# A change to a kernel

A Trainium2 kernel in raw Bass. Each change is traced through the code before it is run; then its result is given, and at the end why.

## The inputs

From the reference program:

~~~python
kernel_name = 'mk_adaln_attn_ffn_d1_seqx_r4_0d9af4'
~~~

The reference program's inputs, by name, type and shape:

~~~text
x: float32 [8, 256, 1024]
itok_B_0_23: int32 [8]
itok_B_6_15: int32 [8]
L0_cond_W: float32 [1024, 1024]
L0_cond_b: float32 [1024]
L0_cond_lora_As: float32 [32, 1024, 16]
L0_cond_lora_Bs: float32 [32, 16, 1024]
L0_attn_W_in: float32 [4096, 1024]
L0_attn_conv_w: float32 [2048, 4]
L0_attn_conv_b: float32 [2048]
L0_attn_Wx: float32 [96, 2048]
L0_attn_dt_ln_w: float32 [64]
L0_attn_b_ln_w: float32 [16]
L0_attn_c_ln_w: float32 [16]
L0_attn_Wdt: float32 [2048, 64]
L0_attn_dt_bias: float32 [2048]
L0_attn_A: float32 [2048, 16]
L0_attn_D_param: float32 [2048]
L0_attn_W_out: float32 [1024, 2048]
L0_cond2_base_weight: float32 [1024, 1024]
L0_cond2_base_bias: float32 [1024]
L0_cond2_lora_A_w: float32 [32, 16, 1024]
L0_cond2_lora_B_w: float32 [32, 1024, 16]
L0_ffn_gate_w: float32 [8, 1024]
L0_ffn_lora_A: float32 [8, 64, 1024]
L0_ffn_lora_B: float32 [8, 1024, 64]
~~~

## The kernel

This version passes the check below. Parts that the changes do not touch are left out, as marked.

~~~python
from contextlib import ExitStack
import numpy as np
import concourse.bass as bass
import concourse.mybir as mybir
from concourse.alu_op_type import AluOpType as ALU
F32 = mybir.dt.float32
I32 = mybir.dt.int32
U32 = mybir.dt.uint32
ACT = mybir.ActivationFunctionType
AX = mybir.AxisListType
P = 128
B = 8
T = 256
# ... lines 14 to 16 left out
NC = D // P
N = 16
R = 64
RX = R + 1 + 2 * N
TAPS = 4
LR = 16
LRG = 32
GR = P // LRG
SLOTS = 32
E = 8
ER = 64
EK = E * ER // P
EG = E * ER
GX = EG // 2 + E
Q = 4
NQ = N // Q
QT = NQ * T
CHUNKS = B * NC
LAST = B - 1
LEAD = 20
# ... lines 37 to 43 stand in the diff
def u_chunks(i):
    b, c = split(i)
    if b == 0:
        if c == 0:
            return []
        if c <= 4:
            return [NC + 2 * (c - 1), NC + 2 * c - 1]
        if c <= 10:
            return [NC + 8 + (c - 5)]
        if c == 11:
            return [NC + 14, NC + 15]
    return [i + LEAD] if i + LEAD < CHUNKS else []
def part_job(i):
    b, c = split(i)
    return ((c - 8) // 4, (c - 8) % 4) if b == LAST and c >= 8 else None
def late_job(i):
    b, c = split(i)
    if b == 0:
        return {13: ("b2", 0, 0), 14: ("g", 0, 5), 15: ("g", 0, 6)}.get(c)
    f, j = b - 1, b + 2
# ... lines 64 to 73 left out
    if c == 11:
        return ("cond", j, 6) if j < B else None
    return {12: ("wb", f, 0), 13: ("A", f, 1), 14: ("wb", f, 1), 15: ("B", f, 0)}[c]
def small_job(i):
# ... lines 78 to 87 left out
    if c == 9 and j < B:
        return ("cond", j, 4)
    if c in (10, 11):
        return (("lg", "wT")[c - 10], f, 0)
# ... lines 92 to 94 left out
def half_job(i):
    b, c = split(i)
    if b == 0:
        if c == 2:
            return ("la", 2, 0)
        return ("cond", 2, c - 3) if 3 <= c <= 10 else None
# ... lines 101 to 103 left out
    if f == 0 and c == 1:
        return ("la", 3, 0)
    if j < B and c in (3, 5, 7, 8, 9, 11):
        return ("cond", j, {3: 0, 5: 1, 7: 2, 8: 3, 9: 5, 11: 7}[c])
    if c == 14 and b + 3 < B:
        return ("la", b + 3, 0)
# ... lines 110 to 115 left out
def small_turn(i):
    kind = small_job(i)[0] if small_job(i) else None
    return {"ms": 0, "wT": 2}.get(kind, 1)
def slot_jobs(i):
    return [j for j in (late_job(i), small_job(i), half_job(i), end_job(i)) if j]
LATE_JOBS = [("la", 1, 0), ("ms", 0, 0), ("dt", 0, 0)] + [late_job(i) for i in range(CHUNKS) if late_job(i)]
HALF_JOBS = [half_job(i) for i in range(CHUNKS) if half_job(i)]
SMALL_JOBS = [("la", 0, 0), ("xp", 0, 0), ("dt", 0, 1)]
for _i in range(CHUNKS):
# ... lines 125 to 132 left out
def job_tiles(job):
    kind, b, k = job
    if kind == "cond":
        return [("cond", b, k)]
# ... lines 137 to 149 left out
def slot_tiles(i):
    tiles = []
    for job in (late_job(i), small_job(i), half_job(i)):
        if job:
            tiles += job_tiles(job)
    if i == 0:
        tiles += [("cond", 1, m) for m in range(3, KH)]
    tiles += [("u", v, 0) for v in u_chunks(i)]
    if i + 1 < CHUNKS:
        tiles += [("gate", i + 1, 0)]
    if part_job(i):
        part, k = part_job(i)
        tiles += [("wo1" if part == 0 else "wo2", 2 * k, 0), ("wo1" if part == 0 else "wo2", 2 * k + 1, 0)]
    return tiles
PRO_TILES = [("cond", 0, m) for m in range(KH)] + [("u", v, 0) for v in range(NC)] + [("cond", 1, 0), ("cond", 1, 1),
    ("gate", 0, 0), ("cond", 1, 2)]
TAIL_TILES = [("wo3", m, 0) for m in range(PAIRS)] + [("A", LAST, m) for m in range(EK)] + [
    ("B", LAST, m) for m in range(PAIRS)]
TILES = list(PRO_TILES)
for _i in range(CHUNKS):
    TILES += slot_tiles(_i)
TILES += TAIL_TILES
TILE_NO = {t: n for n, t in enumerate(TILES)}
# ... lines 173 to 179 stand in the diff
        def sem(name):
            return ctx.enter_context(nc.semaphore(name))
        bc_rows = nc.dram_tensor("bc_rows", (B, 2 * N, T), F32, kind="Internal").ap()
        G_tiles = nc.dram_tensor("G_tiles", (EK, P, KH, P), F32, kind="Internal").ap()
        b2g_rows = nc.dram_tensor("b2g_rows", (B, LR, EG + E), F32, kind="Internal").ap()
# ... lines 185 to 191 stand in the diff
        A_sb = sb("A_sb", [P, NC * N])
        D_sb = sb("D_sb", [P, NC])
        cw = sb("cw", [P, NC, TAPS])
        cb = sb("cb", [P, NC])
        lnw = sb("lnw", [RX, 1])
        one64 = sb("one64", [P, 2])
        cond_bias = sb("cond_bias", [P, KH])
        base_bias = sb("base_bias", [P, KH])
        b2_gate = sb("b2_gate", [P, E])
        bias_gate = sb("bias_gate", [P, E])
        eps = sb("eps", [RX, 1])
        wt = sb("wt", [P, W_RING, KH, P])
        cA = sb("cA", [P, KH, LRG])
        cB = sb("cB", [P, H])
        c2A = sb("c2A", [P, KH, LRG])
        b2g = sb("b2g", [P, EG + E])
        xb = sb("xb", [P, KH, T])
        x2_flat = sb("x2", [P, KH * T + 4 * E])
        h0 = sb("h0", [P, 3, KH, T])
        u_sb = sb("u_sb", [P, U_RING, T])
        delta = sb("delta", [P, NC, T])
        yg_flat = sb("yg", [P, Y_RING * T + 4 * E])
        bc = sb("bc", [P, 2, N, T])
        st = sb("st", [P, ST_RING, NQ, T])
        w_sb = sb("w_sb", [P, 2, T])
        up = sb("up", [P, 2, T + TAPS - 1])
        qg = sb("qg", [P, 2, T])
        xs = sb("xs", [RX, T])
        sq = sb("sq", [RX, T])
        nrm = xs
        la = sb("la", [P, T])
        la2 = sb("la2", [P, T])
        hw = sb("hw", [P, EK, T])
        tmp = sb("tmp", [P, 2, 2, T])
        top = sb("top", [P, 2, E])
        tix = sb("tix", [P, 2, E], U32)
# ... lines 228 to 234 stand in the diff
        st_flat = st[:, :, :, :].rearrange("p a n t -> p (a n t)")
        def GTx(k):
            rows, n = (x2_flat, 0) if k < 4 else (yg_flat, NC * T)
            return rows[:, n + k % 4 * (EG + E):n + (k % 4 + 1) * (EG + E)]
        x7 = h0[:, 2, :, :]
        x7_flat = x7.rearrange("p k t -> p (k t)")
        def x_of(f):
            return x7 if f == LAST else x2[:, :, :]
        b2_all = hw_flat.rearrange("p (k b r) -> p k b r", b=B, k=KH)
        g_stage = yg_flat[:, (NC - 2) * T:NC * T]
        b2_stage = hw_flat[:, 0:EG]
        g_stage2 = hw_flat[:, EG:2 * EG]
        wx_all = st_flat[:, 0:NC * RX].rearrange("p (c r) -> p c r", c=NC)
        Tps = [ctx.enter_context(nc.psum_tensor(f"scan{i}", [P, QT], F32)) for i in range(2)]
        late, ubank, gbank, small = [ctx.enter_context(nc.psum_tensor(n, [P, 512], F32))
                                     for n in ("late", "ubank", "gbank", "small")]
        def quarter(r):
            return Tps[r // 2][:, (r % 2) * 512:(r % 2 + 1) * 512]
        def cond_home(j, m):
# ... lines 254 to 262 left out
        def part_home(i, h):
            if i == CHUNKS - 1:
# ... lines 265 to 281 left out
        B_ld = [sem(f"B_ld{i}") for i in range(Q)]
        C_ld = [sem(f"C_ld{i}") for i in range(Q)]
# ... lines 284 to 291 left out
        gate_mm = sem("gate_mm")
        q_done = sem("q_done")
        u_mm = sem("u_mm")
        u_ev = sem("u_ev")
        up_ev = sem("up_ev")
        conv_step = sem("conv_step")
        u_done = sem("u_done")
        late_mm = sem("late_mm")
        late_ev = sem("late_ev")
        small_mm = sem("small_mm")
        small_ev = sem("small_ev")
        half_mm = sem("half_mm")
        half_ev = sem("half_ev")
        act_step = sem("act_step")
        ln_done = sem("ln_done")
        r_done = sem("r_done")
        nrm_done = sem("nrm_done")
        sp_step = sem("sp_step")
        dadd_done = sem("dadd_done")
        dA_done = sem("dA_done")
# ... lines 312 to 320 stand in the diff
        soft = sem("soft")
        ex_done = sem("ex_done")
        wf_done = sem("wf_done")
        part_mm = sem("part_mm")
        part_ev = sem("part_ev")
        x7_ld = sem("x7_ld")
        t_mm = sem("t_mm")
        t_ev = sem("t_ev")
        t_la2 = sem("t_la2")
# ... lines 330 to 336 stand in the diff
                return half_mm, HALF_NO[job] + 1
            return (late_mm, LATE_NO[job] + 1) if job in LATE_NO else (small_mm, SMALL_NO[job] + 1)
        def emptied(job):
            if job in HALF_NO:
                return half_ev, HALF_NO[job] + 1
            return (late_ev, LATE_NO[job] + 1) if job in LATE_NO else (small_ev, SMALL_NO[job] + 1)
        def done_inc(job):
            return half_mm if job in HALF_NO else late_mm if job in LATE_NO else small_mm
        def ev_inc(job):
            return half_ev if job in HALF_NO else late_ev if job in LATE_NO else small_ev
        def home(job):
            return gbank[:, T:2 * T] if job in HALF_NO else late if job in LATE_NO else small
        def read_tile(tile):
            kind, a, k = tile
            if kind == "gate":
                return gate_mm, a + 1
            if kind == "u":
                return u_mm, a + 1
            if kind == "cond" and a < 2:
                return pc_mm, KH * a + k + 1
# ... lines 357 to 366 left out
            return made(JOB_OF[tile])
        def tile_src(tile):
# ... lines 369 to 373 left out
            if kind == "cond":
# ... lines 375 to 396 left out
        def _(sp):
# ... lines 398 to 421 left out
                    sp.dma_start(cB[g * LRG:g * LRG + LR, :], cond_B[bass.ds(rA, 1)].rearrange("a r o -> r (a o)")
                                 ).then_inc(condB_ld, 16)
            def load_cond(j):
                rA = load_factors(j)
                load_x(j)
                load_rows(j, rA)
            def load_ffn(f):
                r2 = sp.value_load(idx_sb[0:1, B + f:B + f + 1], min_val=0, max_val=SLOTS - 1)
                sp.dma_start(c2A[:, :, 0:LR], lora2_A[bass.ds(r2, 1)].rearrange("a p k r -> p (a k) r")).then_inc(ffn_ld, 16)
                for g in range(GR):
                    sp.dma_start(b2g[g * LRG:g * LRG + LR, :], b2g_rows[f]).then_inc(ffn_ld, 16)
            sp.dma_start(idx_sb[:, 0:B], idx_cond).then_inc(idx_ld, 16)
            sp.dma_start(idx_sb[:, B:2 * B], idx_cond2).then_inc(idx_ld, 16)
            load_x(0)
            sp.wait_ge(idx_ld, 32)
            sp.wait_ge(set_cond, 1)
            rA = load_factors(0)
            load_tile(PRO_TILES[0])
            load_rows(0, rA)
            sp.dma_start(cond_bias[:, :], cond_b).then_inc(cbias_ld, 16)
# ... lines 442 to 448 stand in the diff
                sp.dma_start(st_flat[:, h * NC // 2 * RX:(h + 1) * NC // 2 * RX], Wx[h]).then_inc(wx_ld, 16)
            for t in PRO_TILES[6:KH + 4]:
                load_tile(t)
            sp.wait_ge(pc_mm, KH)
            load_cond(1)
            for t in PRO_TILES[KH + 4:]:
                load_tile(t)
            for i in range(CHUNKS):
                b, c = split(i)
                if i == 2:
                    sp.wait_ge(pc_mm, 2 * KH)
                    load_cond(2)
                    sp.dma_start(x2_flat[:, :], GT_all[:, 0:4 * (EG + E)]).then_inc(gt_ld, 16)
                    sp.dma_start(yg_flat[:, NC * T:], GT_all[:, 4 * (EG + E):]).then_inc(gt_ld, 16)
                if i == 7:
                    for f in range(B):
                        r2 = sp.value_load(idx_sb[0:1, B + f:B + f + 1], min_val=0, max_val=SLOTS - 1)
                        sp.dma_start(b2_all[:, :, f:f + 1, :],
                                     lora2_B[bass.ds(r2, 1)].rearrange("a p k r -> p k a r")).then_inc(b2_ld, 16)
                if c == 13 and b + 3 < B:
                    sp.wait_ge(*made(("cond", b + 2, 7)))
# ... lines 470 to 473 left out
                if c == 3 and b > 0:
                    if b == 1:
                        sp.wait_ge(b2g_st, 32)
                        sp.wait_ge(bias_st, 32 * GR)
                        for g in range(GR):
                            row = g * LRG + LR + E
                            sp.dma_start(b2g[row:row + 1, :], bias_rows[g:g + 1, :]).then_inc(brow_ld, 16)
                            sp.dma_start(b2g[g * LRG + LR:g * LRG + LR + E, EG:EG + E], ident_in[0:E, 0:E]).then_inc(brow_ld, 16)
                    else:
                        sp.wait_ge(*made(("A", b - 2, 1)))
# ... lines 484 to 486 left out
            sp.wait_ge(*made(("A", LAST - 1, 1)))
# ... lines 488 to 491 left out
        def _(pe):
            mm = nc.tensor.matmul
            def adapter(job):
                j = job[1]
                pe.wait_ge(cond_ld, 32 * (j + 1))
                for k in range(KH):
                    g = k % GR * LRG
                    last = mm(home(job)[g:g + LRG, 0:T], cA[:, k, :], xb[:, k, :], start=(k < GR), stop=(k >= GR))
                last.then_inc(done_inc(job), 1)
            def cond_chunk(o, j, m):
                n = TILE_NO[("cond", j, m)]
                pe.wait_ge(*loaded(n))
                for k in range(KH):
                    mm(o, wt[:, n % W_RING, k, :], xb[:, k, :], start=(k == 0), stop=False)
                if m == 0:
                    pe.wait_ge(condB_ld, 16 * GR * (j + 1))
                    pe.wait_ge(*emptied(("la", j, 0)))
                return mm(o, cB[:, m * P:(m + 1) * P], la[:, :], start=False, stop=True)
# ... lines 510 to 517 left out
            def u_chunk(v):
# ... lines 519 to 522 left out
                for k in range(KH):
                    last = mm(o[:, 0:T], wt[:, n % W_RING, k, :], h0[:, b % 3, k, :], start=(k == 0), stop=(k == KH - 1))
                last.then_inc(u_mm, 1)
            def h0_ready(b):
                if b < 2:
                    pe.wait_ge(pc_ev, KH * (b + 1))
                elif b == 2:
                    pe.wait_ge(*emptied(("cond", 2, 7)))
                else:
                    for m in (4, 6, 7):
                        pe.wait_ge(*emptied(("cond", b, m)))
# ... lines 534 to 541 left out
            def gate_chunk(i):
# ... lines 543 to 545 left out
                for k in range(KH):
                    last = mm(ubank[:, T:2 * T], wt[:, n % W_RING, k, :], h0[:, b % 3, k, :],
                              start=(k == 0), stop=(k == KH - 1))
                last.then_inc(gate_mm, 1)
            def sum_states(i):
# ... lines 551 to 561 left out
                for k in range(2):
                    last = mm(gbank[:, 0:T], ident[:, :], st[:, n % ST_RING, k, :], start=(k == 0), stop=(k == 1))
                last.then_inc(id_mm, 1)
            def x_proj(job, cs):
                b = job[1]
                pe.wait_ge(u_done, NC * b + cs[-1] + 1)
                for c in cs:
# ... lines 569 to 571 left out
                    last = mm(home(job)[0:RX, 0:T], wx_tile(n)[:, c % 8, :], u_sb[:, (NC * b + c) % U_RING, :],
# ... lines 573 to 575 left out
            def mean_square(job):
                b = job[1]
                pe.wait_ge(act_step, b + 1)
                mm(home(job)[0:RX, 0:T], mean_w[:, :], sq[:, :], start=True, stop=True).then_inc(done_inc(job), 1)
            def dt_proj(job):
                b, j = job[1], job[2]
                pe.wait_ge(nrm_done, b + 1)
                for h in range(2):
                    c = 2 * j + h
                    last = mm(home(job)[:, h * T:(h + 1) * T], wdt[:, c * P:(c + 1) * P], nrm[0:R + 1, :],
                              start=True, stop=True)
                last.then_inc(done_inc(job), 1)
            def w_out(job, o):
                f, m = job[1], job[2]
                for h in range(2):
                    n = TILE_NO[("wout", f, 2 * m + h)]
                    pe.wait_ge(*loaded(n))
                    for k in range(KH):
                        if m == 0 and h == 1 and k == KH - 1:
                            pe.wait_ge(yg_done, NC * (f + 1))
                        last = mm(o, wt[:, n % W_RING, k, :], yg[:, (NC * f + h * KH + k) % Y_RING, :],
                                  start=(h == 0 and k == 0), stop=(h == 1 and k == KH - 1))
                return last
            def out_part(part, k, i):
                pe.wait_ge(yg_done, i)
                for h in range(2):
# ... lines 602 to 605 left out
                    for j in range(cs):
                        last = mm(o, wt[:, n % W_RING, j, :], yg[:, (NC * LAST + 8 * part + j) % Y_RING, :],
                                  start=(j == 0), stop=(j == cs - 1))
                last.then_inc(part_mm, 1)
            def adapter2(f, o):
                pe.wait_ge(ffn_ld, 16 * (1 + GR) * (f + 1))
                for k in range(KH):
                    g = k % GR * LRG
                    last = mm(o[g:g + LRG, :], c2A[:, k, :], x_of(f)[:, k, :], start=(k < GR), stop=(k >= GR))
                return last
            def logits(o):
                for tc in range(2):
                    tok = slice(tc * P, (tc + 1) * P)
                    last = mm(o[:, tc * E:(tc + 1) * E], la2[:, tok], b2g[:, EG:EG + E], start=True, stop=True)
                return last
            def expert_in(f, m, o):
                n = TILE_NO[("A", f, m)]
                pe.wait_ge(*loaded(n))
                for k in range(KH):
                    mm(o, wt[:, n % W_RING, k, :], x_of(f)[:, k, :], start=(k == 0), stop=False)
                return mm(o, b2g[:, m * P:(m + 1) * P], la2[:, :], start=False, stop=True)
            def expert_one(f, m, o):
                n = TILE_NO[("Bs", f, m)]
                pe.wait_ge(*loaded(n))
                for k in range(EK):
                    last = mm(o, wt[:, n % W_RING, k, :], hw[:, k, :], start=(k == 0), stop=(k == EK - 1))
                return last
            def transformed(rows, o1, o2):
                for kk in range(KH):
                    mm(o1, rows(kk), GTx(kk)[:, 0:GX], start=(kk == 0), stop=(kk == KH - 1))
                    last = mm(o2, rows(kk), GTx(kk)[:, GX:], start=(kk == 0), stop=(kk == KH - 1))
                return last
            def weights_t(o):
                for tc in range(2):
# ... lines 640 to 646 stand in the diff
                for k in range(EK):
                    last = mm(o, wt[:, n % W_RING, (m % 2) * EK + k, :], hw[:, k, :], start=(k == 0), stop=(k == EK - 1))
                return last
            def run(job, i):
                kind, b, k = job
                o = home(job)
                if job in SMALL_NO:
                    pe.wait_ge(small_ev, SMALL_NO[job])
                elif job in HALF_NO:
                    pe.wait_ge(half_ev, HALF_NO[job])
                    if job == ("la", 3, 0):
                        pe.wait_ge(*emptied(("g", 0, 7)))
                else:
                    pe.wait_ge(late_ev, LATE_NO[job])
                    if job == ("b2", 0, 0):
                        pe.wait_ge(*emptied(("g", 0, 4)))
                        for v in u_chunks(11):
                            pe.wait_ge(u_done, v + 1)
                inc = done_inc(job)
                if kind == "la":
                    adapter(job)
                elif kind == "cond":
                    if k == 0:
                        pe.wait_ge(*emptied(("la", b, 0)))
# ... lines 671 to 690 left out
                elif kind == "wT":
                    pe.wait_ge(wf_done, b + 1)
                    weights_t(o).then_inc(inc, 1)
                elif kind == "wb":
                    pe.wait_ge(*emptied(("wT", b, 0)))
# ... lines 696 to 721 left out
                else:
                    pe.wait_ge(half_ev, HALF_NO[("cond", 2, 7)] + 1)
                    pe.wait_ge(yg_done, i - 1)
                    for kk in range(KH):
                        g = kk % GR * LRG
                        mm(o[g:g + 1, 0:GX], base_bias[:, kk:kk + 1], GTx(kk)[:, 0:GX], start=(kk < GR), stop=(kk >= GR))
                    for kk in range(KH):
                        g = kk % GR * LRG
                        last = mm(gbank[g:g + 1, T:2 * T], base_bias[:, kk:kk + 1], GTx(kk)[:, GX:],
                                  start=(kk < GR), stop=(kk >= GR))
                    last.then_inc(inc, 1)
            def pro_x(c):
                if c == 0:
                    pe.wait_ge(*emptied(("la", 0, 0)))
                    pe.wait_ge(wx_ld, 32)
                pe.wait_ge(u_done, c + 1)
                last = mm(small[0:RX, 0:T], wx_all[:, c, :], u_sb[:, c, :], start=(c == 0), stop=(c == NC - 1))
                if c == NC - 1:
                    last.then_inc(small_mm, 1)
            adapter(("la", 0, 0))
# ... lines 742 to 750 left out
            adapter(("la", 1, 0))
            for c in range(NC - 4, NC):
                pro_x(c)
            pe.wait_ge(consts_ld, 16 * N_CONSTS)
            pe.wait_ge(*emptied(("la", 1, 0)))
# ... lines 756 to 764 left out
            for i in range(CHUNKS):
# ... lines 766 to 793 left out
                if i + 1 < CHUNKS:
# ... lines 795 to 797 left out
            i = CHUNKS - 1
            pe.wait_ge(add_done, 3 * i + 1)
            pe.wait_ge(yg_done, i)
            for q in range(2, Q):
                pe.wait_ge(mul_done, 4 * i + q + 1)
                for k in range(NQ):
                    last = mm(gbank[:, 0:T], ident[:, :], st[:, (4 * i + q) % ST_RING, k, :],
                              start=(q == 2 and k == 0), stop=(q == 3 and k == NQ - 1))
            last.then_inc(id_mm, 1)
            def out_rest(m, cs):
                n = TILE_NO[("wo3", m // 2, 0)]
                pe.wait_ge(*loaded(n))
                for c in cs:
                    last = mm(quarter(m % 4)[:, 0:T], wt[:, n % W_RING, (m % 2) * 4 + c - 12, :],
# ... lines 812 to 815 left out
            pe.wait_ge(yg_done, CHUNKS)
# ... lines 817 to 822 left out
            pe.wait_ge(*emptied(small_job(CHUNKS - 1)))
            adapter2(LAST, small[:, 0:T]).then_inc(t_la2, 1)
            for m in range(2):
# ... lines 826 to 828 left out
                for k in range(KH):
                    mm(expert[:, 0:T], wt[:, n % W_RING, k, :], x7[:, k, :], start=(k == 0), stop=False)
# ... lines 831 to 833 left out
                mm(expert[:, 0:T], b2g[:, m * P:(m + 1) * P], la2[:, :], start=False, stop=True).then_inc(t_mm, 1)
# ... lines 835 to 841 left out
            for m in range(KH):
# ... lines 843 to 846 left out
                for k in range(EK):
                    if m == 0:
                        pe.wait_ge(t_ev, KH + EK + k + 1)
                    last = mm(quarter(m % 4)[:, 0:T], wt[:, n % W_RING, (m % 2) * EK + k, :], hw[:, k, :],
# ... lines 851 to 853 left out
        def _(act):
            fn = nc.scalar.activation
            def adapter(job):
                act.wait_ge(*made(job))
                fn(la[:, :], home(job)[:, 0:T], ACT.Copy, scale=2.0).then_inc(ev_inc(job), 1)
# ... lines 859 to 877 left out
            def x_evac(job):
                act.wait_ge(*made(job))
                fn(sq[:, :], home(job)[0:RX, 0:T], ACT.Square, bias=one64[0:RX, 0:1]).then_inc(act_step, 1)
                fn(xs[:, :], home(job)[0:RX, 0:T], ACT.Identity, bias=one64[0:RX, 0:1]).then_inc(ev_inc(job), 1)
            def ms_evac(job):
                act.wait_ge(*made(job))
# ... lines 884 to 886 left out
            def dt_evac(job):
                b, j = job[1], job[2]
                n = 8 * b + j
                act.wait_ge(*made(job))
# ... lines 891 to 905 left out
            def load_rows(b, which, q):
                src = bc_rows[b:b + 1, which * N + q * NQ:which * N + (q + 1) * NQ, :].rearrange("a n t -> a (n t)")
                act.dma_start(bc[:, which, q * NQ:(q + 1) * NQ, :].rearrange("p n t -> p (n t)"),
                              src.to_broadcast([P, QT])).then_inc((B_ld, C_ld)[which][q], 16)
# ... lines 910 to 914 left out
            def load_C(b, q):
                act.wait_ge(bc_st, 16 * (b + 1))
                if b:
                    act.wait_ge(mul_done, 4 * (NC * b - 1) + q + 1)
# ... lines 919 to 930 left out
                act.dma_start(pair_of(x2, k), pair_of(x[f], k)).then_inc(x2_ld[k], 16)
            def evac(job, i=0):
                kind, b, k = job
                o = home(job)
                if kind == "la":
                    adapter(job)
                elif kind == "cond":
                    act.wait_ge(*made(job))
                    cond_evac(o[:, 0:T], b, k).then_inc(ev_inc(job), 1)
                elif kind == "xp":
                    x_evac(job)
                elif kind == "ms":
                    ms_evac(job)
                elif kind == "dt":
                    dt_evac(job)
                elif kind == "la2":
                    act.wait_ge(*made(job))
                    fn(la2[:, :], o[:, 0:T], ACT.Identity, bias=one64[:, 1:2]).then_inc(ev_inc(job), 1)
                elif kind == "A":
                    act.wait_ge(*made(job))
# ... lines 951 to 956 stand in the diff
                    if k:
                        act.wait_ge(G_st, 16 * k)
                    if k >= 5:
                        act.wait_ge(yg_done, i - 1)
                    stage = g_stage if k < 5 else g_stage2
                    fn(stage[:, 0:T], o[:, 0:T], ACT.Copy)
                    fn(c2A[:, k, LR:LR + E], o[:, T:GX], ACT.Copy)
                    fn(stage[:, T:2 * T], late[:, 0:T] if k < 5 else gbank[:, T:2 * T], ACT.Copy
                       ).then_inc(ev_inc(job), 1)
                    act.wait_ge(*emptied(job))
                    act.dma_start(G_tiles[:, :, k, :].rearrange("g p c -> p g c"),
                                  stage.rearrange("p (g c) -> p g c", g=EK)).then_inc(G_st, 16)
                elif kind in ("b2", "bias"):
                    stage, gate = (b2_stage, b2_gate) if kind == "b2" else (g_stage, bias_gate)
                    act.wait_ge(*made(job))
                    act.wait_ge(yg_done, i - 1)
                    if kind == "bias":
                        act.wait_ge(G_st, 16 * 5)
                    fn(stage[:, 0:T], o[:, 0:T], ACT.Copy)
# ... lines 976 to 978 left out
                    if kind == "b2":
                        rows = b2g_rows.rearrange("b r c -> (b r) c")
                        act.dma_start(rows[:, 0:EG], b2_stage).then_inc(b2g_st, 16)
                        act.dma_start(rows[:, EG:EG + E], b2_gate[:, :]).then_inc(b2g_st, 16)
                    else:
                        for g in range(GR):
                            row = slice(g * LRG, g * LRG + 1)
                            act.dma_start(bias_rows[g:g + 1, 0:EG], g_stage[row, :]).then_inc(bias_st, 16)
                            act.dma_start(bias_rows[g:g + 1, EG:EG + E], bias_gate[row, :]).then_inc(bias_st, 16)
            def decay(i, q):
# ... lines 989 to 992 left out
                if n >= 2:
                    act.wait_ge(mul_done, n - 1)
                else:
                    act.wait_ge(u_done, NC)
                t = Tps[q % 2][:, :].rearrange("p (n t) -> p n t", n=NQ)
                fn(t[:, :, 0], iota[:, 0:NQ], ACT.Copy, scale=0.0)
                for k in range(NQ):
                    col = c * N + q * NQ + k
                    last = fn(t[:, k, 1:T], delta[:, c, 1:T], ACT.Exp, scale=A_sb[:, col:col + 1])
# ... lines 1002 to 1004 left out
            def softmax_exp(f):
                act.wait_ge(soft, SOFT_STEPS * f + 2)
                o = gbank[:, T:2 * T] if f == LAST else small
                fn(o[:, 4 * E:6 * E], o[:, 2 * E:4 * E], ACT.Exp).then_inc(ex_done, 1)
            evac(("la", 0, 0))
# ... lines 1010 to 1013 left out
            act.wait_ge(consts_ld, 16 * N_CONSTS)
# ... lines 1015 to 1019 left out
            evac(("la", 1, 0))
# ... lines 1021 to 1034 left out
            for q in range(Q):
# ... lines 1036 to 1038 left out
            for i in range(CHUNKS):
# ... lines 1040 to 1100 left out
                if i + 1 < CHUNKS:
# ... lines 1102 to 1108 left out
                if i + 1 < CHUNKS:
# ... lines 1110 to 1126 left out
            fn(wT[:, :], ubank[0:E, 0:T], ACT.Copy).then_inc(t_wT, 1)
# ... lines 1128 to 1137 left out
        def _(dve):
            v_ = nc.vector
            def conv_tap(v, k):
# ... lines 1141 to 1145 left out
                v_.scalar_tensor_tensor(cv_home(v), up[:, e, k:k + T], cw[:, c, k:k + 1], cv_home(v), ALU.mult, ALU.add
                                        ).then_inc(conv_step, 1)
            def norm(b):
                dve.wait_ge(r_done, b + 1)
                dve.wait_ge(*emptied(("xp", b, 0)))
                v_.scalar_tensor_tensor(nrm[:, :], xs[:, :], lnw[:, 0:1], home(("ms", b, 0))[0:RX, 0:T], ALU.mult,
                                        ALU.mult).then_inc(nrm_done, 1)
                dve.wait_ge(nrm_done, b + 1)
                dve.sem_inc(ev_inc(("ms", b, 0)), 1)
            def plane(n):
                return st[:, n % ST_RING, :, :].rearrange("p n t -> p (n t)")
            def scan(i, q):
                n = 4 * i + q
                x_ = plane(n)
                dve.wait_ge(dA_done, n + 1)
                dve.wait_ge(dbu_done, n + 1)
                v_.tensor_tensor_scan(Tps[q % 2][:, :], Tps[q % 2][:, :], x_, 0.0, ALU.mult, ALU.add).then_inc(scan_done, 1)
            def mul(i, q):
                b, c = split(i)
                n = 4 * i + q
                if c == 0:
# ... lines 1167 to 1180 stand in the diff
                    dve.wait_ge(*made(half_job(i + 1)))
                v_.scalar_tensor_tensor(gbank[:, 0:T], u_sb[:, i % U_RING, :], D_sb[:, i % NC:i % NC + 1], gbank[:, 0:T],
                                        ALU.mult, ALU.add).then_inc(y_step, 1)
            def y_gate(i):
                dve.wait_ge(y_step, i + 1)
                v_.tensor_tensor(yg[:, i % Y_RING, :], qg[:, i % 2, :], gbank[:, 0:T], ALU.mult).then_inc(yg_done, 1)
            def evac(job):
                kind, f, k = job
                dve.wait_ge(*made(job))
                o = home(job)
                if kind == "wout":
                    if k % 2 == 0:
                        dve.wait_ge(x2_ld[k // 2], 16 * (f + 1))
                    v_.tensor_tensor(x2[:, k, :], x2[:, k, :], o[:, 0:T], ALU.add).then_inc(ev_inc(job), 1)
                elif kind == "wb":
                    dve.wait_ge(*emptied(("A", f, k)))
                    d = hw_flat[:, 2 * k * T:2 * (k + 1) * T]
                    v_.tensor_tensor(d, d, o[:, :], ALU.mult).then_inc(ev_inc(job), 1)
                elif kind == "Bs":
                    v_.tensor_tensor(x2[:, k, :], x2[:, k, :], o, ALU.add).then_inc(ev_inc(job), 1)
                else:
                    d = x2_flat[:, 2 * k * T:2 * (k + 1) * T]
                    v_.tensor_tensor(d, d, o[:, :], ALU.add).then_inc(ev_inc(job), 1)
# ... lines 1204 to 1206 left out
            def logit_tiles(f):
                o = logit_home(f)
                return [o[:, n * 2 * E:(n + 1) * 2 * E].rearrange("p (t e) -> p t e", t=2) for n in range(5)]
            def soft_max_in(f):
# ... lines 1211 to 1214 left out
                else:
                    dve.wait_ge(*made(("lg", f, 0)))
                v_.tensor_reduce(mx, lg, AX.X, ALU.max).then_inc(soft, 1)
                dve.wait_ge(soft, s0 + 1)
                for t in range(2):
                    last = v_.tensor_scalar(lm[:, t, :], lg[:, t, :], mx[:, t:t + 1], None, ALU.subtract)
                last.then_inc(soft, 1)
            def soft_max_step(f, n):
                s0 = SOFT_STEPS * f
                ex, oh0, oh1 = logit_tiles(f)[2:5]
                if n == 0:
                    dve.wait_ge(ex_done, f + 1)
                    for t in range(2):
                        last = v_.max(top[:, t, :], ex[:, t, :])
                    last.then_inc(soft, 1)
                elif n == 1:
                    dve.wait_ge(soft, s0 + 3)
                    v_.tensor_reduce(s2, top[:, :, 0:2], AX.X, ALU.add).then_inc(soft, 1)
                    for t in range(2):
                        last = v_.max_index(tix[:, t, :], top[:, t, :], ex[:, t, :])
                    last.then_inc(soft, 1)
                elif n == 2:
                    dve.wait_ge(soft, s0 + 5)
                    v_.reciprocal(rs, s2).then_inc(soft, 1)
                    v_.tensor_copy(tixf[:, :, :], tix[:, :, :]).then_inc(soft, 1)
                elif n == 3:
                    dve.wait_ge(soft, s0 + 7)
                    for t in range(2):
                        for i, o in enumerate((oh0, oh1)):
                            last = v_.tensor_scalar(o[:, t, :], iota[:, :], tixf[:, t, i:i + 1], top[:, t, i:i + 1],
                                                    ALU.is_equal, ALU.mult)
                    last.then_inc(soft, 1)
                elif n == 4:
                    dve.wait_ge(soft, s0 + 8)
                    both = logit_home(f)[:, 6 * E:10 * E].rearrange("p (i t e) -> p t e i", i=2, t=2)
                    v_.tensor_reduce(ex, both, AX.X, ALU.add).then_inc(soft, 1)
                else:
                    dve.wait_ge(soft, s0 + 9)
                    for t in range(2):
                        last = v_.tensor_scalar(wf[:, t, :], ex[:, t, :], rs[:, t:t + 1], None, ALU.mult)
# ... lines 1255 to 1259 left out
            v_.memset(cA[:, :, :], 0.0)
            v_.memset(cB[:, :], 0.0).then_inc(set_cond, 1)
            v_.memset(c2A[:, :, :], 0.0)
            v_.memset(b2g[:, :], 0.0)
            v_.memset(eps[:, :], 1e-6)
            v_.memset(up[:, :, :], 0.0).then_inc(set_up, 1)
            dve.wait_ge(consts_ld, 16 * N_CONSTS)
# ... lines 1267 to 1273 left out
            def take_rest(i):
                if part_job(i):
# ... lines 1276 to 1278 left out
                    v_.tensor_tensor(x7[:, 2 * k, :], x7[:, 2 * k, :], part_home(i, 0), ALU.add)
                    v_.tensor_tensor(x7[:, 2 * k + 1, :], x7[:, 2 * k + 1, :], part_home(i, 1), ALU.add
                                     ).then_inc(part_ev, 1)
                if small_job(i) and small_job(i)[0] == "B":
                    evac(small_job(i))
                if half_job(i) and half_job(i)[0] == "Bs":
                    evac(half_job(i))
            for i in range(CHUNKS):
                b, c = split(i)
                weigh = b and c == 11
                scan(i, 0)
                if i:
                    take_late(i - 1)
                if weigh:
                    soft_max_step(b - 1, 0)
                scan(i, 1)
                if i:
                    take_rest(i - 1)
                if weigh:
                    soft_max_step(b - 1, 1)
                mul(i, 0)
                if weigh:
                    soft_max_step(b - 1, 2)
# ... lines 1302 to 1308 stand in the diff
                if weigh:
                    soft_max_step(b - 1, 5)
                if i:
                    for v in u_chunks(i - 1):
                        for k in range(TAPS - 1):
                            conv_tap(v, k)
                if c == 13 and b < LAST:
                    norm(b + 1)
                scan(i, 3)
                if i == CHUNKS - 1:
                    y_sum(i - 1)
                    y_gate(i - 1)
                mul(i, 2)
                if b and c == 10:
                    soft_max_in(b - 1)
                mul(i, 3)
                if i and i < CHUNKS - 1:
                    if i == NC - 1:
                        dve.wait_ge(G_st, 16 * 5)
                        dve.wait_ge(bias_st, 32 * GR)
                    if i == NC + 1:
                        dve.wait_ge(*made(("g", 0, 7)))
                    y_sum(i - 1)
                    y_gate(i - 1)
            take_late(CHUNKS - 1)
            take_rest(CHUNKS - 1)
            y_sum(CHUNKS - 1)
            y_gate(CHUNKS - 1)
            for m in range(KH):
# ... lines 1338 to 1340 left out
                v_.tensor_tensor(x7[:, m, :], x7[:, m, :], quarter(m % 4)[:, 0:T], ALU.add).then_inc(t_ev, 1)
            soft_max_in(LAST)
            for n in range(6):
                soft_max_step(LAST, n)
            for m in range(EK):
                dve.wait_ge(t_mm, KH + EK + m + 1)
                dve.wait_ge(t_ev, KH + m + 1)
                v_.tensor_tensor(hw[:, m, :], hw[:, m, :], wb_home(m), ALU.mult).then_inc(t_ev, 1)
            for m in range(KH):
                dve.wait_ge(t_mm, KH + 2 * EK + m + 1)
                v_.tensor_tensor(x7[:, m, :], x7[:, m, :], quarter(m % 4)[:, 0:T], ALU.add).then_inc(t_ev, 1)
        @block.gpsimd
        def _(pool):
            tt = nc.gpsimd.tensor_tensor
            def weight(i):
                b, c = split(i)
                pool.wait_ge(dadd_done, 8 * b + c // 2 + 1)
                pool.wait_ge(u_done, i + 1)
                tt(w_sb[:, i % 2, :], delta[:, c, :], u_sb[:, i % U_RING, :], ALU.mult).then_inc(w_done, 1)
            def dbu(i, q):
                b, c = split(i)
                n = 4 * i + q
                if c == 0:
# ... lines 1364 to 1378 stand in the diff
                   ).then_inc(add_done, 1)
            def fold(i):
                t = st[:, (4 * i + 3) % ST_RING, :, :]
                pool.wait_ge(add_done, 3 * i + 2)
                tt(t[:, 0:2, :], t[:, 0:2, :], t[:, 2:4, :], ALU.add).then_inc(add_done, 1)
            def delta_add(b, j):
                pool.wait_ge(sp_step, 2 * (8 * b + j) + 2)
# ... lines 1386 to 1407 stand in the diff
    from concourse.bass_utils import run_bass_kernel_spmd
    a = {k: np.asarray(v) for k, v in inputs.items()}
    def cols(v):
        return v.reshape(-1, P).T
    def tiles(w):
        o, i = w.shape
        return w.reshape(o // P, P, i // P, P).transpose(0, 3, 2, 1)
    mean = np.zeros((RX, RX), np.float32)
    for lo, hi in ((0, R), (R + 1, R + 1 + N), (R + 1 + N, RX)):
        mean[lo:hi, lo:hi] = 1.0 / (hi - lo)
    mean[R, R] = 1.0 - 1e-6
    one = np.ones((1,), np.float32)
    unit = np.zeros((P, 2), np.float32)
    unit[R, 0] = 1.0
    unit[LR + E::LRG, 1] = 1.0
# ... lines 1423 to 1429 stand in the diff
    ffn_b = a["L0_ffn_lora_B"].reshape(E, PAIRS, 2, P, ER)
    ffn_b = ffn_b.reshape(EK, 2, PAIRS, 2, P, ER).transpose(2, 1, 5, 3, 0, 4)
    lay = [
        ("x", a["x"].reshape(B, T, KH, P).transpose(0, 3, 2, 1)),
        ("idx_cond", a["itok_B_0_23"].reshape(1, B)),
        ("idx_cond2", a["itok_B_6_15"].reshape(1, B)),
        ("cond_W", tiles(a["L0_cond_W"])),
        ("cond_b", cols(a["L0_cond_b"])),
        ("cond_A", a["L0_cond_lora_As"].reshape(SLOTS, KH, P, LR).transpose(0, 2, 1, 3)),
        ("cond_B", a["L0_cond_lora_Bs"]),
        ("W_in", tiles(a["L0_attn_W_in"])),
        ("conv_w", a["L0_attn_conv_w"].reshape(NC, P, TAPS).transpose(1, 0, 2)),
        ("conv_b", cols(a["L0_attn_conv_b"])),
        ("Wx", wx),
        ("ln_w", np.concatenate([a["L0_attn_dt_ln_w"], one, a["L0_attn_b_ln_w"], a["L0_attn_c_ln_w"]]).reshape(RX, 1)),
        ("unit", unit),
        ("Wdt", np.concatenate([a["L0_attn_Wdt"].T, a["L0_attn_dt_bias"].reshape(1, D)], 0)),
        ("A_mat", a["L0_attn_A"].reshape(NC, P, N).transpose(1, 0, 2).reshape(P, NC * N)),
        ("D_par", cols(a["L0_attn_D_param"])),
        ("W_out", tiles(a["L0_attn_W_out"]).reshape(KH, P, 2, KH, P).transpose(0, 2, 1, 3, 4)),
        ("base_W", tiles(a["L0_cond2_base_weight"].T)),
        ("base_b", cols(a["L0_cond2_base_bias"])),
        ("lora2_A", a["L0_cond2_lora_A_w"].reshape(SLOTS, LR, KH, P).transpose(0, 3, 2, 1)),
        ("lora2_B", a["L0_cond2_lora_B_w"].reshape(SLOTS, KH, P, LR).transpose(0, 2, 1, 3)),
        ("GT_all", GT_all.reshape(P, KH * (EG + E))),
# ... lines 1455 to 1461 stand in the diff
    arrays, aps = {}, {}
    for name, v in lay:
        v = np.ascontiguousarray(v)
        arrays["in_" + name] = v
        aps[name] = nc.dram_tensor("in_" + name, v.shape, mybir.dt.from_np(v.dtype), kind="ExternalInput").ap()
    out = nc.dram_tensor("out", (B, P, KH, T), F32, kind="ExternalOutput").ap()
    build(nc, *[aps[n] for n, _ in lay], out)
    r = run_bass_kernel_spmd(nc, [arrays], core_ids=[0])
    got = r.results[0]["out"]
    return got.transpose(0, 3, 2, 1).reshape(B, T, H)
~~~

## The check

Each version is built for the chip and then run in the instruction-level simulator with its race detector on. The run must end, and the outputs must be finite and agree with the reference within bounds. A version can fail by a data race, a semaphore race, a deadlock, NaN or inf, wrong values, a read of memory that it has not written, or a refusal by the build. The simulator fills memory that was never written with NaN and refuses most reads of bytes that still belong to an earlier tile.

## Change 1, to the kernel above

~~~diff
--- before.py
+++ after.py
@@ -37,7 +37,7 @@
 W_RING = 6
 U_RING = 21
 Y_RING = 24
-ST_RING = 6
+ST_RING = 7
 PAIRS = KH // 2
 def split(i):
     return i // NC, i % NC
@@ -173,7 +173,7 @@
 JOB_OF = {t: job for job in LATE_JOBS + SMALL_JOBS + HALF_JOBS for t in job_tiles(job)}
 def build(nc, x, idx_cond, idx_cond2, cond_W, cond_b, cond_A, cond_B, W_in, conv_w, conv_b, Wx, ln_w, unit, Wdt,
           A_mat, D_par, W_out, base_W, base_b, lora2_A, lora2_B, GT_all, ffn_B,
-          ident_in, mean_in, sel_in, iota_in, out):
+          ident_in, mean_in, iota_in, out):
     with ExitStack() as ctx:
         def sb(name, shape, dt=F32):
             return ctx.enter_context(nc.sbuf_tensor(name, shape, dt))
@@ -185,7 +185,6 @@
         bias_rows = nc.dram_tensor("bias_rows", (GR, EG + E), F32, kind="Internal").ap()
         ident = sb("ident", [P, P])
         mean_w = sb("mean_w", [RX, RX])
-        sel = sb("sel", [E, EG])
         iota = sb("iota", [P, E])
         idx_sb = sb("idx_sb", [1, 2 * B], I32)
         wdt = sb("wdt", [R + 1, D])
@@ -228,7 +227,7 @@
         tixf = sb("tixf", [P, 2, E])
         wf = sb("wf", [P, 2, E])
         sc = sb("sc", [P, 3, 2])
-        wT = sb("wT", [E, T])
+        wT = la[0:E, :]
         x2 = x2_flat[:, 0:KH * T].rearrange("p (k t) -> p k t", k=KH)
         yg = yg_flat[:, 0:Y_RING * T].rearrange("p (k t) -> p k t", k=Y_RING)
         hw_flat = hw[:, :, :].rearrange("p k t -> p (k t)")
@@ -312,9 +311,9 @@
         w_done = sem("w_done")
         dbu_done = sem("dbu_done")
         scan_done = sem("scan_done")
-        prod_done = sem("prod_done")
         mul_done = sem("mul_done")
         add_done = sem("add_done")
+        acc_st = [sem(f"acc_st{i}") for i in range(2)]
         id_mm = sem("id_mm")
         y_step = sem("y_step")
         yg_done = sem("yg_done")
@@ -330,7 +329,7 @@
         t_lg = sem("t_lg")
         t_wT = sem("t_wT")
         block = ctx.enter_context(nc.Block())
-        N_CONSTS = 12
+        N_CONSTS = 11
         SOFT_STEPS = 10
         def made(job):
             if job in HALF_NO:
@@ -442,7 +441,7 @@
             for t in PRO_TILES[1:6]:
                 load_tile(t)
             for dst, src in ((cb, conv_b), (D_sb, D_par), (lnw, ln_w), (one64, unit), (mean_w, mean_in), (ident, ident_in),
-                             (A_sb, A_mat), (wdt, Wdt), (sel, sel_in), (iota, iota_in), (base_bias, base_b)):
+                             (A_sb, A_mat), (wdt, Wdt), (iota, iota_in), (base_bias, base_b)):
                 sp.dma_start(dst[:, :], src).then_inc(consts_ld, 16)
             sp.dma_start(cw[:, :, :], conv_w).then_inc(consts_ld, 16)
             for h in range(2):
@@ -640,7 +639,10 @@
                     last = mm(o[0:E, tc * P:(tc + 1) * P], wf[:, tc, :], ident[:, :], start=True, stop=True)
                 return last
             def weights_b(m, o):
-                return mm(o, sel[:, m * P:(m + 1) * P], wT[:, :], start=True, stop=True)
+                for e in range(2):
+                    pick = ident[0:E, 2 * m + e:2 * m + e + 1].to_broadcast([E, ER])
+                    last = mm(o[e * ER:(e + 1) * ER, :], pick, wT[:, :], start=True, stop=True)
+                return last
             def expert_out(f, m, o):
                 n = TILE_NO[("B", f, m // 2)]
                 pe.wait_ge(*loaded(n))
@@ -951,6 +953,8 @@
                     fn(hw_flat[:, 2 * k * T:2 * (k + 1) * T], o[:, :], ACT.Copy).then_inc(ev_inc(job), 1)
                 elif kind == "wT":
                     act.wait_ge(*made(job))
+                    if b + 3 < B:
+                        act.wait_ge(*made(("cond", b + 3, 7)))
                     fn(wT[:, :], o[0:E, 0:T], ACT.Copy).then_inc(ev_inc(job), 1)
                 elif kind == "g":
                     act.wait_ge(*made(job))
@@ -1167,14 +1171,7 @@
                     dve.wait_ge(C_ld[q], 16 * (b + 1))
                 dve.wait_ge(scan_done, n + 1)
                 cq = bc[:, 1, q * NQ:(q + 1) * NQ, :].rearrange("p n t -> p (n t)")
-                if q == 1:
-                    v_.tensor_tensor(Tps[1][:, :], Tps[1][:, :], cq, ALU.mult).then_inc(prod_done, 1)
-                else:
-                    v_.tensor_tensor(plane(n), Tps[q % 2][:, :], cq, ALU.mult).then_inc(mul_done, 1)
-            def add_first(i):
-                dve.wait_ge(prod_done, i + 1)
-                dve.wait_ge(mul_done, 4 * i + 1)
-                v_.tensor_tensor(plane(4 * i + 1), Tps[1][:, :], plane(4 * i), ALU.add).then_inc(mul_done, 1)
+                v_.tensor_tensor(plane(n), Tps[q % 2][:, :], cq, ALU.mult).then_inc(mul_done, 1)
             def y_sum(i):
                 dve.wait_ge(id_mm, i + 1)
                 if i + 1 < CHUNKS and half_job(i + 1):
@@ -1302,7 +1299,6 @@
                 mul(i, 1)
                 if weigh:
                     soft_max_step(b - 1, 3)
-                add_first(i)
                 if weigh:
                     soft_max_step(b - 1, 4)
                 scan(i, 2)
@@ -1364,15 +1360,24 @@
                     pool.wait_ge(B_ld[q], 16 * (b + 1))
                 if q == 0:
                     pool.wait_ge(w_done, i + 1)
-                if q == 2 and i:
-                    pool.wait_ge(mul_done, 4 * i - 2)
-                if q == 1 and i >= 2:
+                if q == 2 and i >= 2:
                     pool.wait_ge(id_mm, i - 1)
+                if q == 3 and i:
+                    pool.wait_ge(acc_st[0], 16 * i)
                 tt(st[:, n % ST_RING, :, :], w_sb[:, i % 2:i % 2 + 1, :].to_broadcast([P, NQ, T]),
                    bc[:, 0, q * NQ:(q + 1) * NQ, :], ALU.mult).then_inc(dbu_done, 1)
+            def add_dma(i, k):
+                n = 4 * i + k
+                pool.wait_ge(mul_done, n + 1)
+                if k == 2:
+                    pool.wait_ge(acc_st[0], 16 * (i + 1))
+                pool.dma_start(st[:, n % ST_RING, :, :], st[:, (n - 1) % ST_RING, :, :], accum_op=ALU.add
+                               ).then_inc(acc_st[k - 1], 16)
             def add(i, k):
                 n = 4 * i + k
-                if k == 3:
+                if k == 2:
+                    pool.wait_ge(acc_st[0], 16 * (i + 1))
+                else:
                     pool.wait_ge(add_done, 3 * i + 1)
                 pool.wait_ge(mul_done, n + 1)
                 tt(st[:, n % ST_RING, :, :], st[:, n % ST_RING, :, :], st[:, (n - 1) % ST_RING, :, :], ALU.add
@@ -1386,22 +1391,23 @@
                 tt(delta[:, 2 * j:2 * j + 2, :], delta[:, 2 * j:2 * j + 2, :], tmp[:, j % 2, :, :], ALU.add
                    ).then_inc(dadd_done, 1)
             delta_add(0, 0)
+            delta_add(0, 1)
             weight(0)
-            dbu(0, 0)
-            delta_add(0, 1)
-            for q in range(1, Q):
+            for q in range(Q):
                 dbu(0, q)
             for i in range(CHUNKS):
+                last = i + 1 == CHUNKS
+                add_dma(i, 1)
                 for b, j in softplus_of(i - 1):
                     delta_add(b, j)
-                if i + 1 < CHUNKS:
+                if not last:
                     weight(i + 1)
                     for q in range(3):
                         dbu(i + 1, q)
                 add(i, 2)
-                if i + 1 < CHUNKS:
-                    add(i, 3)
-                    fold(i)
+                add(i, 3)
+                fold(i)
+                if not last:
                     dbu(i + 1, 3)
 def kernel(**inputs):
     import concourse.bacc as bacc
@@ -1423,7 +1429,6 @@
     wx = a["L0_attn_Wx"]
     wx = np.concatenate([wx[:R], np.zeros((1, D), np.float32), wx[R:]], 0).reshape(RX, 2, NC // 2, P)
     wx = wx.transpose(1, 3, 2, 0).reshape(2, P, NC // 2 * RX)
-    sel = np.repeat(np.eye(E, dtype=np.float32), ER, axis=1)
     experts = a["L0_ffn_lora_A"].reshape(E * ER, KH, P).transpose(2, 1, 0)
     gate_t = a["L0_ffn_gate_w"].reshape(E, KH, P).transpose(2, 1, 0)
     GT_all = np.concatenate([experts[:, :, 0:EG // 2], gate_t, experts[:, :, EG // 2:]], 2)
@@ -1455,7 +1460,6 @@
         ("ffn_B", ffn_b.reshape(PAIRS, P, 2 * EK, P)),
         ("ident", np.eye(P, dtype=np.float32)),
         ("mean", mean),
-        ("sel", sel),
         ("iota", np.tile(np.arange(E, dtype=np.float32), (P, 1))),
     ]
     nc = bacc.Bacc("TRN2", target_bir_lowering=False, num_devices=1, dynamic_dma_scratch_size=1024)
~~~

### Trace

**Step 1. The hunks in order.**
- `ST_RING` 6 to 7: `st` grows one 4096-byte plane, and every `% ST_RING` index moves.
- `sel_in` leaves the signature, `sel` leaves SBUF, and `wT` becomes `la[0:E, :]`.
- Semaphores: `prod_done` goes, two `acc_st` come.
- `N_CONSTS` 12 to 11, with one load removed.
- `weights_b`: two matmuls from a broadcast `ident` column instead of one from `sel`.
- ACT `wT` evacuation gains a wait on `("cond", b + 3, 7)`.
- DVE: `mul(i, 1)` writes its plane and increments `mul_done`; `add_first` goes.
- Pool: `dbu` waits change, `add_dma` is new, `add(i, 2)` waits on `acc_st[0]`.
- Pool program: prologue reordered; `add(i, 3)` and `fold(i)` now run for every chunk, the last included.
- Host: `sel` leaves `lay`.

**Step 2. Space.** Bytes per partition, with KH 8, H 1024, NC 16, RX 97, EK 4. `ident` to `wdt`: 512+388+32+64+8192 = 9188. `A_sb` to `eps`: 1024+64+256+64+4+8+32·4+4 = 1552, sum 10740. `wt` 24576, `cA` 1024, `cB` 4096, `c2A` 1024, `b2g` 2080: 43540. `xb` 8192, `x2` 8320, `h0` 24576, `u_sb` 21504, `delta` 16384, `yg` 24704, `bc` 32768: 179988. `st` 7·4096 = 28672: 208660. `w_sb` 2048, `up` 2072, `qg` 2048, `xs`, `sq`, `la`, `la2` 4096, `hw` 4096, `tmp` 4096: 227116. Small softmax tiles 280: 227396. The active partition is 229376; less the declared 1024 of scratch, about 228,200 remains. It fits with about 800 bytes left, less some padding.

**Step 3. Constants.** Loads on `consts_ld`: cb, D_sb, lnw, one64, mean_w, ident, A_sb, wdt, iota, base_bias, then cw. That is 11, equal to `N_CONSTS`. `lay` ends ffn_B, ident, mean, iota, the order of the signature.

**Step 4. `weights_b`.** Old column `m*128 + r` of `sel` selects expert 2m + r // 64. New: e = 0 writes rows 0:64 from `ident` column 2m, e = 1 writes rows 64:128 from column 2m + 1. The values are the same. The stationary operand is [8, 64] with element step 0 on the free dimension, and dim 0 still steps one row. Outputs start at partitions 0 and 64, which are column-tile starts. Each `start=True` clears bits, not data, and nothing accumulates there. The increment is on the second matmul, and matmuls complete in order.

**Step 5. `wT` in `la`.** Does the write destroy `la` while `cond_chunk` still reads it? For f = 0 the `wT` job is in block 1, c = 11, and `cond` j = 3 runs in c = 3 to 11 of that block. ACT waits for `("cond", 3, 7)`, the half job of that same slot. The late job `("cond", 3, 6)` shares the slot; the PE order of late and half stands in lines left out. Next, at c = 14 the late job `("wb", f, 1)` reads `wT` while half job `("la", b + 3, 0)` leads to a rewrite of `la`. This is ordered if PE runs the late job before the half job; those lines are left out too, though `slot_tiles` lists late first. For f = 5 and later there is no `cond` job for `b + 3`, so the guard `b + 3 < B` drops out. This stays open but not condemned.

**Step 6. Ring reuse.** `dbu(i, q)` overwrites plane n − 7.
- q = 0 hits plane 1 of i − 2, last read by `add(i-2, 2)`; `add(i-2, 3)` waited for that one's completion.
- q = 1 hits plane 2 of i − 2, read by `add(i-2, 3)`; `fold` waited `add_done` 3(i−2)+2.
- q = 2 hits plane 3 of i − 2, read by PE; `id_mm` ≥ i − 1 covers chunks 0 to i − 2.
- q = 3 hits plane 0 of i − 1, read by the DMA; `acc_st[0]` ≥ 16i covers it. First use: n = 7, i = 1, wait 16.

All four are closed.

**Step 7. `add_dma`.** `add_dma(i, 1)` waits `mul_done` 4i + 2, so DVE's `mul(i, 0)` and `mul(i, 1)` are both done. It accumulates plane 4i into plane 4i + 1 from the Pool queue, the queue which the Trainium skill's DMA page requires for an accumulate. That page also warns that a DMA sharing a semaphore with another in flight can be miscounted. Only one is in flight: `add(i, 2)` waits 16(i + 1) before the next issue. `acc_st[1]` is never incremented or waited on. `decay`'s wait `mul_done, n - 1` still means mul n − 2 has read its `Tps`, since `mul_done` now rises once per q in order.

**Step 8. Hang?** `add_dma(i, 1)` needs scans 0 and 1 of chunk i, whose `dbu` were issued in the previous trip. `delta_add(0, 1)` ahead of `dbu(0, 0)` waits `sp_step` 4, fed by the prologue job `("dt", 0, 1)`. No cycle shows in the printed lines.

**Step 9. The last chunk.** Take i = CHUNKS − 1 = 127. Before, Pool ran only `add(127, 2)`; `add(127, 3)` and `fold(127)` were under `if i + 1 < CHUNKS`. Now both run unconditionally. Does the consumer on PE match? PE's tail is outside every hunk: `pe.wait_ge(add_done, 3 * i + 1)`, `pe.wait_ge(yg_done, i)`, then for q = 2 and 3 `pe.wait_ge(mul_done, 4 * i + q + 1)` and four identity matmuls each over `st[:, (4 * i + q) % ST_RING, k, :]`. So PE sums plane 510 and plane 511, slots 6 and 0.

Pool's `add(127, 3)` waits `add_done` 382 and `mul_done` 512, then writes slot 0 as plane 511 + plane 510. `fold(127)` writes slot 0's first half again. PE's read of slot 0 waits `add_done` 382, `yg_done` 127 and `mul_done` 512. None of these says that `add(127, 3)` has finished; that would be 383. Pool has no wait on `id_mm` here. The Pool write and the PE read of slot 0 are unordered in both directions.

The value also depends on timing. If Pool goes first, plane 510 counts twice and the fold adds half of plane 511 again, so y of the last chunk is wrong. If PE goes first it is right.

**Step 10. Weighing.** The missing order in step 9 rests wholly on printed lines and exists on every schedule. The wrong value follows from the same fault but only on some timings, and the `la` question of step 5 rests on lines not visible. The race detector should report the `st` plane of chunk 127, Pool's `add(i, 3)` or `fold` against PE's tail matmuls, as a data race.

Verdict before the run: it fails with a data race (chance of passing: 4 in 100).

### Result

The version failed with a data race.

~~~text
RaceCondition: Single-core race (core 0)
READ(st) without proper synchronization with prior op WRITE(st) which is Pool instruction #1220, but this READ is only synchronized with Pool instructions through #1219.
Prior Instruction I-21708 :  PL TensorTensor wait:S[mul_done]>=512 out=[dt.float32@st_set:[[7168, 128], [1, 1024]]] in=[dt.float32@st_set:[[7168, 128], [1, 1024]], dt.float32@st_set+6144:[[7168, 128], [1, 1024]]] op=AluOpType.add  update:S[add_done]++1
Current Instruction I-8319 :  PE Matmult wait:S[mul_done]>=512 out=[dt.float32@gbank_set:[[512, 128], [1, 256]]] in=[dt.float32@st_set:[[7168, 128], [1, 256]], dt.float32@ident_set:[[128, 128], [1, 128]]] start_tensor_calc=False stop_tensor_calc=False tile_size=(128, 128) tile_position=(0, 0) 
~~~

## Trying a fix

Step 9 found this. The Pool instruction #1220, waiting `mul_done` 512 and adding st+6144 (plane 510, slot 6) into offset 0 (plane 511, slot 0), is `add(127, 3)`. The PE Matmult waiting 512 is the tail's q = 3 read. Dropping the last-chunk guard set it off.

~~~diff
--- before.py
+++ after.py
@@ -1406,7 +1406,7 @@
                         dbu(i + 1, q)
                 add(i, 2)
-                add(i, 3)
-                fold(i)
                 if not last:
+                    add(i, 3)
+                    fold(i)
                     dbu(i + 1, 3)
 def kernel(**inputs):
~~~

Pool now ends chunk 127 with `add(127, 2)`, which raises `add_done` to 382, exactly what the PE tail awaits. Plane 510 then holds the first three products and plane 511 the fourth, so the eight tail matmuls count each once. Earlier chunks and the DMA accumulate stay as changed. No space or new wait is added. The remaining risk is a later fault in the tail's use of `la` as `wT`, or wrong values, which the race hid. Chance of passing: 92 in 100.

The patched version passed the check.

The pass confirms that the race on `st` in chunk 127 is gone and that the outputs agree with the reference; the patched version was not run on a chip. The patch cures the fault. It gives up running `add(127, 3)` and `fold(127)`. The PE tail was another place to mend: wait for `add_done` 384, then sum only k = 0 and 1 of plane 511. No run tested that.

## Why change 1 failed

The rule is that a wait covers only the increments it counts, so it does not order the reader after a writer whose increment lies beyond the awaited count. That writer races with the reader unless something else orders the two. Here PE awaits `add_done` 382, `add(127, 3)` raises it to 383 and `fold(127)` to 384, and Pool does not wait for PE's read. The guard `if i + 1 < CHUNKS:` protected these lines before the change: the last chunk then had no such writer. A chip could give wrong values too: the Trainium skill's architecture page calls unsynchronized access by two engines to the same memory a real hazard.

The trace in hindsight. The verdict before the run was right, and step 9 decided it.

One side remark in step 9 is inexact: "plane 510 counts twice and the fold adds half of plane 511 again". If Pool finishes first, the fold works on the sum of planes 510 and 511, so the k = 2 and 3 parts of plane 510 would count three times. This does not touch the race.

Step 2 used sizes whose defining lines are left out, and its sums recount correctly. Step 5 rested on left-out PE order and stayed open. The patched version keeps `wT` in `la` and passed, so the simulator raised no objection there; that settles nothing about the chip.

To carry over. When work is moved out of a last-iteration guard, read the consumer's separate tail code: check that some wait orders it with the added writer, and that it does not already do that work itself.
